# A change to a kernel

A Trainium2 kernel in raw Bass. Each change is traced through the code before it is run; then its result is given, and at the end why.

## The inputs

From the reference program:

~~~python
kernel_name = 'mk_adaln_d1_jaxref_r4_22f9aa'
~~~

The reference program's inputs, by name, type and shape:

~~~text
L0_attn_x: float32 [2, 1024, 512]
L0_attn_Wq: float32 [512, 512]
L0_attn_Wk: float32 [32, 512]
L0_attn_Wv: float32 [32, 512]
L0_attn_Wo: float32 [512, 512]
L0_attn_w_pre: float32 [512]
L0_attn_w_qn: float32 [32]
L0_attn_w_kn: float32 [32]
L0_ffn_router_weight: float32 [64, 512]
L0_ffn_e_bias: float32 [64]
L0_ffn_w_gate: float32 [64, 512, 176]
L0_ffn_w_up: float32 [64, 512, 176]
L0_ffn_w_down: float32 [64, 176, 512]
L0_ffn_sh_gate: float32 [512, 176]
L0_ffn_sh_up: float32 [512, 176]
L0_ffn_sh_down: float32 [176, 512]
L0_c: float32 [2, 512]
L0_wmod: float32 [512, 3072]
~~~

## The kernel

This version passes the check below. Parts that the changes do not touch are left out, as marked.

~~~python
import concourse.bass as bass
from concourse import mybir
from contextlib import ExitStack
B, S, D = 2, 1024, 512
H, HD = 16, 32
P = 128
NTOK = B * S
TPB = S // P
NT = NTOK // P
KC = D // P
GH = 4
NG = H // GH
E, EI, TOPK, GROUPS, TOPG = 64, 176, 8, 8, 4
CAP = 2 * 1024 * TOPK // E
# ... lines 15 to 18 left out
EXTRA = CAP
IA = 112
IB = EI - IA
NSH = NTOK // CAP
FRONT = 6
LAST = FRONT + E
TPF = 2
NF = NT // TPF
# ... lines 27 to 36 left out
RT = 4
LANE = 32
X_LOADS = (0, 2), (2, 4), (4, 8), (8, 12), (12, 16)
ROUTES = ((0, 4), (4, 4), (8, 4), (12, 2), (14, 2))
NR = len(ROUTES)
# ... lines 42 to 45 left out
FIRST, END = -3, (NT + 2) * H + H // 2
# ... lines 47 to 53 left out
def build_program(nc, x, c_t, wmod, wq_t, wkv_t, wo_t, w_pre, w_qn, w_kn, router_t, e_bias,
# ... lines 55 to 59 left out
    h2_dram = nc.dram_tensor("h2_dram", [NTOK + EXTRA, D + E], f32).ap()
    acc_dram = [nc.dram_tensor(f"acc_dram{p}", [NTOK + EXTRA, D], f32).ap() for p in range(2)]
    rows_dram = nc.dram_tensor("rows_dram", [B, 4 * D], f32).ap()
    ctx = ExitStack()
    with ctx:
# ... lines 65 to 68 left out
        xres = sb(ctx, "xres", [P, NT, D])
        con = sb(ctx, "con", [P, NCONST])
        mods = sb(ctx, "mods", [P, 3, B, D])
        mcol = sb(ctx, "mcol", [P, 2, KC, B])
# ... lines 73 to 77 left out
        mhalf = sb(ctx, "mhalf", [P, NT + 1])
        token = sb(ctx, "token", [P, NT])
# ... lines 80 to 83 left out
        mv = sb(ctx, "mv", [P, NT, 2])
        ve = sb(ctx, "ve", [P, NT])
        rstd = sb(ctx, "rstd", [P, NT])
        center = sb(ctx, "center", [P, NT])
# ... lines 88 to 102 left out
        ct_s = sb(pre, "ct_s", [P, KC, B])
# ... lines 104 to 138 left out
        wts = sb(att, "wts", [P, RT, E])
# ... lines 140 to 143 left out
        h2 = sb(att, "h2", [P, 2, D])
        h2T = sb(att, "h2T", [P, KC, P])
        sq = sb(att, "sq", [P, H + 1, HD])
        kT = sb(att, "kT", [P, B, S], f32r)
        v_sb = sb(att, "v_sb", [P, B, TPB, HD])
# ... lines 149 to 172 left out
        gb = sb(moe, "gb", [P, B, D])
# ... lines 174 to 178 left out
        sh_d_hi, sh_d_lo = [None] * B, [None] * B
        sh_d_hi[0] = sb(moe, "sh_d_hi0", [P, 2, D], f32r)
        sh_d_lo[0] = sb(moe, "sh_d_lo0", [IA, D], f32r)
        sh_end = sb(moe, "sh_end", [P, NF // 2 * TPF * D - KC * 2 * EI - 5 * D])
        sh_gu_hi = sb(moe, "sh_gu_hi", [P, KC, 2 * EI], f32r)
        sh_gu_lo = sb(moe, "sh_gu_lo", [P, KC, 2 * EI], f32r)
        sh_d_hi[1] = sb(moe, "sh_d_hi1", [P, 2, D], f32r)
        sh_d_lo[1] = sb(moe, "sh_d_lo1", [IA, D], f32r)
# ... lines 187 to 229 left out
        s_h2_out = [sem(f"s_h2_out{p}") for p in range(2)]
        s_wts, s_wts_out = sem("s_wts"), sem("s_wts_out")
# ... lines 232 to 257 left out
        s_hot_row, s_hot_col, s_hot, s_place, s_found, s_slots = (sem("s_" + n) for n in (
            "hot_row", "hot_col", "hot", "place", "found", "slots"))
        s_T, s_xa, s_xd, s_gu, s_act, s_hidden, s_hh, s_hid, s_dn, s_ya, s_yd = (sem("s_e" + n) for n in (
            "T", "xa", "xd", "gu", "act", "hidden", "hh", "hid", "dn", "ya", "yd"))
        s_guh, s_gul, s_dh, s_dl, s_shh, s_shl, s_shg = (sem("s_" + n) for n in (
            "guh", "gul", "dh", "dl", "shh", "shl", "shg"))
# ... lines 264 to 279 left out
        SUM_BANK = dict(zip(range(SUMMED, NT), (2, 4, 3, 5, 6, 7, 0, 1)))
# ... lines 281 to 336 left out
        STATS = ((0, 2), (2, 4), (4, 8), (8, 12), (12, 16))
        STATS_AT = 10, 4 * H + 4, 8 * H + 4
        def route_of(t):
            return next(r for r, (begin, n) in enumerate(ROUTES) if begin <= t < begin + n)
        COUNTED, ROUTED = 23, 33
        def route_at(r, n):
            if r < 2:
                return (RT * r + 8) * H + 6 + n // 2 + (1 if n >= COUNTED else 0)
            begin = (NT, NT + 2)[r - 2] * H + (6, -2)[r - 2]
            return begin + n // 4 if n < COUNTED else begin + 7 + (n - COUNTED) // 4
        COUNT_AT = (NT // 2 + 1) * H + 1, (NT // 2 + 5) * H + 1, route_at(2, 0) + 6, route_at(3, 0) + 6
# ... lines 348 to 378 left out
        def stack_due(m):
            found = []
            for t in range(NT):
# ... lines 382 to 387 left out
        def due(m, part, steps=1):
            found = [(*divmod(m - AT[part] - n, H), n) for n in range(steps)]
            return [(t, n) for t, rest, n in found if rest == 0 and 0 <= t < NT]
# ... lines 391 to 405 left out
        def _(sp):
# ... lines 407 to 428 left out
            for n in range(4):
                sp.dma_start(rows_dram[:, n * D:(n + 1) * D], mod_rows[LANE * n:LANE * n + B, :]).then_inc(s_rows_out, 16)
            sp.wait_ge(s_rows_out, 64)
            for b in range(B):
                sp.dma_start(mods[:, :, b, :], rows_dram[b, 0:3 * D].rearrange("(n d) -> n d", d=D).unsqueeze(0)
                             .to_broadcast([P, 3, D])).then_inc(s_gates, 16)
            sp.wait_ge(s_zero, 1)
            def store_weights(r):
                sp.wait_ge(s_wts, r + 1)
                sp.dma_start(h2_dram[r * RT * P:(r + 1) * RT * P, D:D + E].rearrange("(t p) e -> p t e", p=P),
                             wts[:, :, :]).then_inc(s_wts_out, 16)
            zeros = h2[:, :, :].rearrange("p a n -> p (a n)")
            sp.dma_start(h2_dram[NTOK:NTOK + EXTRA, :].rearrange("(t p) n -> p t n", p=P),
                         zeros[:, 0:D + E].unsqueeze(1).to_broadcast([P, EXTRA // P, D + E])).then_inc(s_init, 16)
            for p in range(2):
                sp.dma_start(acc_dram[p].rearrange("(t p) n -> p t n", p=P),
                             zeros[:, 0:D].unsqueeze(1).to_broadcast([P, (NTOK + EXTRA) // P, D])).then_inc(s_init, 16)
            def load_shared(n, at):
                for p in range(2):
                    sp.wait_ge(s_h2_out[p], 16 * (n + 1))
                for h in range(HALVES):
                    sp.dma_start(xg[at % RING][:, h, 0:D], h2_dram[n * CAP + h * P:n * CAP + (h + 1) * P, 0:D])\
                      .then_inc(s_xg[at % RING], 16)
            for t in range(CT * CLOSE):
                if t == CT * (CLOSE - 1):
                    sp.wait_ge(s_mm, pieces_before(NT))
                    sp.wait_ge(s_sc, 2 * steps_before(CLOSE))
                    for b in range(B):
                        sp.dma_start(gb[:, b, :], rows_dram[b, 3 * D:4 * D].unsqueeze(0).to_broadcast([P, D])).then_inc(s_gb, 16)
                    sp.dma_start(sh_gu[:, :, :], sh_gate_up).then_inc(s_sh_w, 16)
                    sp.dma_start(sh_d[:, 0, :], sh_down[0:IA, :]).then_inc(s_sh_w, 16)
                    sp.dma_start(sh_d[0:IB, 1, :], sh_down[IA:EI, :]).then_inc(s_sh_w, 16)
                    for n in range(RING):
                        load_shared(n, n)
                sp.wait_ge(s_h2, t + 1)
                sp.dma_start(h2_dram[t * P:(t + 1) * P, 0:D], h2[:, t % 2, :]).then_inc(s_h2_out[t % 2], 16)
                if t % RT == 0 and t:
                    store_weights(t // RT - 1)
            def load_up(e, p):
                sp.dma_start(e_gu[p][:, :, :], gate_up[ds(e, 1), :, :, :].rearrange("a p c n -> p (a c) n"))\
                  .then_inc(s_wu[p], 16)
            def load_down(e, p):
                sp.dma_start(e_d[p][:, 0, :], w_down[ds(e, 1), 0:IA, :].rearrange("a i n -> (a i) n"))\
                  .then_inc(s_wd[p], 16)
                sp.dma_start(e_d[p][0:IB, 1, :], w_down[ds(e, 1), IA:EI, :].rearrange("a i n -> (a i) n"))\
                  .then_inc(s_wd[p], 16)
            sp.wait_ge(s_sc, 2 * steps_before(NCHUNK))
            sp.wait_ge(s_T, RING)
            load_shared(RING, RING)
            sp.wait_ge(s_pv, steps_before(NCHUNK) // 2)
            sp.wait_ge(s_at, NT)
            for p in range(2):
                load_up(p, p)
                load_down(p, p)
# ... lines 483 to 488 stand in the diff
                    sp.wait_ge(s_gul, e + 1)
                    load_up(e + 2, p)
                    sp.wait_ge(s_dl, e + 1)
                    load_down(e + 2, p)
            av = [acc_dram[p][0:NTOK, :].rearrange("(t p) n -> p t n", p=P) for p in range(2)]
            for n in range(FRONT, NSH):
                sp.wait_ge(s_T, n + E)
                load_shared(n, n + E)
            sp.wait_ge(s_added[0], 16 * HALVES * adds_before(E, 0))
            for c in range(NF):
                if c == NF // 2:
                    sp.wait_ge(s_gul, E)
                    sp.wait_ge(s_dl, E)
                sp.dma_start(first_part(c), av[0][:, TPF * c:TPF * c + TPF, :]).then_inc(s_acc_a[c], 16)
            sp.wait_ge(s_added[1], 16 * HALVES * adds_before(E, 1))
            for c in (*ON_PE, *ON_DVE):
                sp.dma_start(acc_b[:, c, :, :], av[1][:, TPF * c:TPF * c + TPF, :]).then_inc(s_acc_b[c], 16)
            ov = out.rearrange("(t p) n -> p t n", p=P)
            for c in STORE_ORDER:
                if c in ON_PE:
                    sp.wait_ge(s_copied, TPF * (c + 1) - SUMMED)
                else:
                    sp.wait_ge(s_fin, c + 1)
                sp.dma_start(ov[:, TPF * c:TPF * c + TPF, :], xres[:, TPF * c:TPF * c + TPF, :]).then_inc(s_out, 16)
            sp.wait_ge(s_out, 16 * NF)
        @block.gpsimd
        def _(pool):
            def inv_sqrt(dst, src, n):
                return pool.tensor_tensor(dst, src, mhalf[:, 0:n], ALU.pow)
            pool.memset(h2[:, :, :], 0.0).then_inc(s_zero, 1)
            def tiles_rstd(k):
                tiles = slice(*STATS[k])
                pool.wait_ge(s_var, k + 1)
                inv_sqrt(rstd[:, tiles], ve[:, tiles], STATS[k][1] - STATS[k][0])
                pool.drain()
                pool.tensor_tensor(center[:, tiles], center[:, tiles], rstd[:, tiles], ALU.mult).then_inc(s_rstd, 1)
            tiles_rstd(0)
            tiles_rstd(1)
            def head_rms(t):
                pool.wait_ge(s_ms, t + 1)
                inv_sqrt(rr[:, :], ms[:, :], H + 1).then_inc(s_rr, 1)
            def tile_rstd(t):
                slot = t % 2
                pool.wait_ge(s_var2, t + 1)
                inv_sqrt(rstd2[:, slot:slot + 1], ve2[:, slot:slot + 1], 1).then_inc(s_rstd2, 1)
            def causal(q, g, kt):
                n = step_of(q, g, kt)
                pool.wait_ge(s_exp, 2 * n + 2)
                at = first_query(q, kt)
                tile = probs[:, n % PROBS, :, at:at + P]
                pool.affine_select(out=tile, in_=tile, compare_op=ALU.is_ge, fill=0.0, base=0,
                                   pattern=[[0, GH], [1, P]], channel_multiplier=-1).then_inc(s_mask, 1)
            def row_rms(q):
                pool.wait_ge(s_oms, q + 1)
# ... lines 543 to 559 left out
            for p in range(2):
                pool.wait_ge(s_h2_out[p], 16 * (NT // 2))
            pool.wait_ge(s_slots, 1)
            pool.wait_ge(s_wts_out, 16 * NR)
            pool.wait_ge(s_init, 48)
            def gather(e):
                r = (e + FRONT) % RING
                pool.wait_ge(s_xd, e + FRONT - RING + 1)
                for h in range(HALVES):
                    at = e * HALVES + h
                    pool.indirect_dma_start(
                        out=xg[r][:, h, :], out_offset=None, in_=h2_dram,
                        in_offset=bass.IndirectOffsetOnAxis(ap=slots[:, at:at + 1], axis=0)).then_inc(s_eg[r], 16)
            def add_rows(e):
# ... lines 574 to 579 left out
                pool.wait_ge(s_ya, e + FRONT + 1)
                pool.wait_ge(s_yd, e + FRONT + 1)
# ... lines 582 to 593 left out
        def _(act):
# ... lines 595 to 601 left out
            act.activation(silu_c[:, :, 0:B], ct_s[:, :, :], ACT.Silu).then_inc(s_silu, 1)
# ... lines 603 to 627 left out
            def normalise(t):
                for k, (begin, _) in enumerate(STATS):
                    if t == begin:
# ... lines 631 to 697 left out
            def logits_out(t):
# ... lines 699 to 702 left out
                act.activation(ex[:, t - ROUTES[r][0], :], ps[:, tile_bank(t), 0:E], ACT.Exp, scale=-1.0).then_inc(s_ex, 1)
            def store_rows(t):
                act.wait_ge(s_h2, t + 1)
                act.dma_start(h2_dram[t * P:(t + 1) * P, 0:D], h2[:, t % 2, :]).then_inc(s_h2_out[t % 2], 16)
            def store_weights(r):
                begin, n = ROUTES[r]
                act.wait_ge(s_wts, r + 1)
                act.dma_start(h2_dram[begin * P:(begin + n) * P, D:D + E].rearrange("(t p) e -> p t e", p=P),
                              wts[:, 0:n, :]).then_inc(s_wts_out, 16)
            def weigh(t, half):
                act.wait_ge(s_hot_row, 2 * t + half + 1)
                part = hot_row[:, half, :, :]
                act.activation(part, part, ACT.Copy, scale=token[:, t:t + 1]).then_inc(s_hot, 1)
            flat = "p a n -> p (a n)"
            def shared_up_hi():
                act.wait_ge(s_sh_w, 48)
                act.activation(sh_gu_hi[:, :, :].rearrange(flat), sh_gu[:, :, :].rearrange(flat), ACT.Copy).then_inc(s_shh, 1)
            def shared_down_hi(b):
                act.wait_ge(s_shg, b + 1)
                act.activation(sh_d_hi[b][0:IA, 0, :], sh_gated[0:IA, 0, :], ACT.Copy)
                act.activation(sh_d_hi[b][0:IB, 1, :], sh_gated[0:IB, 1, :], ACT.Copy).then_inc(s_shh, 1)
            act.add_instruction(mybir.InstLoadActFuncSet(name=nc.get_next_instruction_name(), act_func_set_id=LN_EXP_SET))
            for m in range(FIRST * H, END):
# ... lines 726 to 752 left out
                for t in range(3 * RT):
                    for half in range(2):
                        if m == hot_at(t) + half:
                            weigh(t, half)
                if m == (NT + 1) * H:
                    shared_up_hi()
                for b in range(B):
                    if m == (NT + 1) * H + 3 + 3 * b:
                        shared_down_hi(b)
                if m == route_at(3, ROUTED - 1):
                    store_weights(3)
            def rows_hi(n, p):
                hold(act, s_gu, n + 1)
                act.wait_ge(s_T, n + 3)
                act.activation(x_hi[p][:, :, :].rearrange(flat), pair(0).rearrange(flat), ACT.Copy).then_inc(s_xa, 1)
            def gates(n, p):
                hold(act, s_hidden, n + 1)
                act.wait_ge(s_gu, n + 3)
                act.activation(gact_a[p][:, :], ps[0:IA, 2 + gate_bank(n, p), 0:CAP], ACT.Silu)
                act.activation(gact_b[p][:, :], ps[0:IB, 4 + gate_bank(n, p), 0:CAP], ACT.Silu).then_inc(s_act, 1)
            def hidden_hi(n, p):
                hold(act, s_dn, n + 1)
                act.wait_ge(s_hidden, n + 3)
                act.activation(hid_hi[p][0:IA, 0, :], hid[:, 0, :], ACT.Copy)
                for r in range(2):
                    last = act.activation(hid_hi[p][r * IB:(r + 1) * IB, 1, :], hid[0:IB, 1, :], ACT.Copy)
                last.then_inc(s_hh, 1)
            def split_down(hi, whole):
                act.activation(hi[0:IA, 0, :], whole[:, 0, :], ACT.Copy)
                return act.activation(hi[0:IB, 1, :], whole[0:IB, 1, :], ACT.Copy)
            def up_hi(e, p, loads):
                hold(act, s_gu, e + (FRONT + 1))
                hold(act, s_wu[p], loads * 16)
                act.activation(e_gu_hi[p][:, :, :].rearrange(flat), e_gu[p][:, :, :].rearrange(flat), ACT.Copy)\
                   .then_inc(s_guh, 1)
            def down_hi(e, p, loads):
                hold(act, s_dn, e + (FRONT + 1))
                hold(act, s_wd[p], loads * 32)
                split_down(e_d_hi[p], e_d[p]).then_inc(s_dh, 1)
            def step(n, p):
                gates(n + 1, 1 - p)
                rows_hi(n + 2, p)
                hidden_hi(n + 1, 1 - p)
            a, b = CT * CLOSE, CT * CLOSE + 1
            rows_hi(0, 0)
            for t in (12, 13):
                for half in range(2):
                    weigh(t, half)
            store_rows(a)
            rows_T(a)
            logits_out(a)
            gates(0, 0)
            rows_hi(1, 1)
            store_rows(b)
            rows_T(b)
# ... lines 808 to 819 stand in the diff
            down_hi(0, 0, 1)
            step(FRONT - 1, 1)
            def weighted(e, p):
                hold(act, s_yfree, e + 1)
                hold(act, s_dn, e + FRONT + 3)
                act.activation(y[p][:, 0, :], ps[:, 6, :], ACT.Copy,
                               scale=weight[:, ds(e * HALVES, 1)]).then_inc(s_ya, 1)
            with act.Fori(0, E // 2 - 1) as i:
                for p in range(2):
                    e = i * 2 + p
                    up_hi(e + 2, p, i + 2)
                    down_hi(e + 1, 1 - p, i + (1 + p))
                    step(e + FRONT, p)
                    weighted(e, p)
            down_hi(E - 1, 1, E // 2)
            for p in range(2):
                step(E - 2 + p + FRONT, p)
                weighted(E - 2 + p, p)
            gates(LAST + 1, 1)
            hidden_hi(LAST + 1, 1)
            for t in range(SUMMED, NT):
                act.wait_ge(s_sum, t - SUMMED + 1)
                act.activation(xtile(t), ps[:, SUM_BANK[t], :], ACT.Copy).then_inc(s_copied, 1)
        @block.tensor
        def _(pe):
            def keep_warm(place):
                for _ in range(WARM.get(place, 0)):
                    pe.matmul(ps[:, PV_BANK, :].rearrange("p (a k) -> p a k", k=P), ones_b[:, :], ones_b[:, :].unsqueeze(1).to_broadcast([P, 4, P]), start=True, stop=True)
            def turn_x(t):
                keep_warm(("turn_x", t))
                pe.wait_ge(s_xn, t + 1)
                if t:
                    pe.wait_ge(s_qk, t)
                for cc in range(KC):
                    last = pe.transpose(ps[:, T_BANK, cc * P:(cc + 1) * P], xn[:, cc * P:(cc + 1) * P], ident)
                last.then_inc(s_xT, 1)
            def project_kv(t, cc):
                if cc == 0:
                    keep_warm(("key_value", t))
                    pe.wait_ge(s_hT, t + 1)
                    if 2 <= t < STACK_IN_Z + 3:
                        pe.wait_ge(s_packT, t - 1)
                    if t >= STACK_IN_Z + 3:
                        pe.wait_ge(s_qT, (t - 2) * NG)
                last = pe.matmul(ps[:, T_BANK, 0:2 * HD], hT[:, cc, :], wkv[:, cc, :], start=(cc == 0),
                                 stop=(cc == KC - 1))
                if cc == KC - 1:
                    last.then_inc(s_kv, 1)
            def project_q(t, cc):
                if cc == 0:
                    keep_warm(("query", t))
                    pe.wait_ge(s_kve, t + 1)
                last = pe.matmul(ps[:, T_BANK, :], hT[:, cc, :], wq[:, cc, :], start=(cc == 0), stop=(cc == KC - 1))
                if cc == KC - 1:
                    last.then_inc(s_q, 1)
            def pack(t):
                keep_warm(("pack", t))
                pe.wait_ge(s_parts, t + 1)
                pe.wait_ge(s_hT, min(t + 3, NT))
                pe.wait_ge(s_qk, min(t + 2, NT))
# ... lines 880 to 907 left out
            def stack(t, q4):
                keep_warm(("stack", t))
                if q4 == 0:
# ... lines 911 to 914 left out
                    if t >= STACK_IN_Z:
                        pe.wait_ge(s_packT, min(t + 2, NT))
# ... lines 917 to 921 left out
            def scores(q, g, kt):
# ... lines 923 to 925 left out
                for pr in range(2):
                    if wide_units(2 * n + pr) >= 4:
                        pe.wait_ge(s_exp, 2 * n + pr - 3)
                    elif wide_units(2 * n + pr) >= 2:
                        pe.wait_ge(s_max, pieces_before(NT))
# ... lines 931 to 966 left out
            def out_project(t, half):
                q, j = divmod(t, CT)
                if half == 0 and j == 0:
                    pe.wait_ge(s_oms, q + 1)
                if half == 0 and t == CT * CLOSE - 1:
                    pe.wait_ge(s_qT, NT * NG)
                elif half == 0 and j and q < CLOSE:
                    pe.wait_ge(s_ex, t)
                for g in (2 * half, 2 * half + 1):
                    last = pe.matmul(ps[:, tile_bank(t), :], oT[:, q % 2, g, j * P:(j + 1) * P], wo[:, g, :], start=(g == 0),
                                     stop=(g == NG - 1))
                if half:
# ... lines 979 to 993 left out
            def count(r):
# ... lines 995 to 997 left out
                elif r == 2:
                    pe.wait_ge(s_qT, NT * NG)
# ... lines 1000 to 1002 left out
                else:
                    pe.wait_ge(s_ex, NT)
                for i in range(ROUTES[r][1]):
# ... lines 1006 to 1011 left out
            def place(t):
                pe.wait_ge(s_hot, 2 * t + 2)
                pe.wait_ge(s_hot_col, 2 * t + 2)
                pe.wait_ge(s_found, t)
                if t < 2 * RT:
                    pe.wait_ge((s_atd, s_ex, s_atd, s_atd)[t % RT], RT * (t // RT) + (6, 6, 7, 8)[t % RT])
                elif t == 2 * RT:
                    pe.wait_ge(s_posr, 3)
                elif t == CT * CLOSE - 2:
                    pe.wait_ge(s_posr, 4)
                for j in range(TOPK):
                    last = pe.matmul(place_bank(t), hot_row[:, j // 4, :, j % 4], hot_col[:, j // 4, :, j % 4], start=(j == 0), stop=(j == TOPK - 1))
                last.then_inc(s_place, 1)
            def modulation_rows(k):
                if k == 0:
                    for half in range(2):
                        pe.wait_ge(s_rows_in[half], 16)
# ... lines 1029 to 1054 left out
            for m in range(FIRST * H, END):
# ... lines 1056 to 1058 left out
                if 0 <= t < NT:
# ... lines 1060 to 1083 left out
                for tile in range(3 * RT):
                    if m == place_at(tile):
                        place(tile)
                for q in chunk_due(m, "gram"):
                    gram(q)
                for tile, half in tile_due(m, "project", 2):
                    out_project(tile, half)
# ... lines 1091 to 1119 left out
            def up_first(n, p, w_hi, w_lo):
                both, gate, upper = up_parts(n, p)
                pe.wait_ge(s_hidden, n + 2 if isinstance(n, int) and n < EARLY else n + 1)
                pe.wait_ge(s_xa, n + 1)
                for to in (both, gate):
                    for k in range(2):
                        products(to, k, p, w_hi, w_lo)
            def up_second(n, p, w_hi, w_lo):
                both, gate, upper = up_parts(n, p)
                pe.wait_ge(s_xd, n + 1)
                for to in (both, gate):
                    products(to, 2, p, w_hi, w_lo)
            def up_third(n, p, w_hi, w_lo):
                both, gate, upper = up_parts(n, p)
                for k in range(3):
                    last = products(upper, k, p, w_hi, w_lo)
                last.then_inc(s_gu, 1)
            def up(n, p, w_hi, w_lo):
                up_first(n, p, w_hi, w_lo)
                up_second(n, p, w_hi, w_lo)
                up_third(n, p, w_hi, w_lo)
            def down(n, p, w_hi, w_lo):
                pe.wait_ge(s_hid, n + 1)
                pe.wait_ge(s_ya, n)
                pe.wait_ge(s_yd, n)
                products = ((hid_hi[p][0:IA, 0, :], w_hi[0:IA, 0, :]), (hid_hi[p][:, 1, :], w_hi[:, 1, :]),
                            (hid_hi[p][0:IA, 0, :], w_lo[:, :]), (hid_lo[p][0:IA, 0, :], w_hi[0:IA, 0, :]),
                            (hid_lo[p][:, 1, :], w_hi[:, 1, :]))
                for h in range(HALVES):
                    for k, (left, w) in enumerate(products):
                        last = pe.matmul(ps[:, 6 + h, :], left[:, h * P:(h + 1) * P], w, start=(k == 0),
                                         stop=(k == len(products) - 1))
                last.then_inc(s_dn, 1)
            def down_last(n, p):
                w_hi, w_lo = sh_d_hi[B - 1], sh_d_lo[B - 1]
                pe.wait_ge(s_hid, n + E + 1)
                products = ((hid_hi[p][0:IA, 0, :], w_hi[0:IA, 0, :]), (hid_hi[p][:, 1, :], w_hi[:, 1, :]),
                            (hid_hi[p][0:IA, 0, :], w_lo[:, :]), (hid_lo[p][0:IA, 0, :], w_hi[0:IA, 0, :]),
                            (hid_lo[p][:, 1, :], w_hi[:, 1, :]))
                for h in range(HALVES):
                    for k, (left, w) in enumerate(products):
                        last = pe.matmul(ps[:, SUM_BANK[n * HALVES + h], :], left[:, h * P:(h + 1) * P], w, start=(k == 0), stop=False)
                last.then_inc(s_dn, 1)
            def turn_shared(n):
                turn_rows(n, n % RING, s_xg, n // RING + 1)
            a, b = CT * CLOSE, CT * CLOSE + 1
            turn_shared(0)
            pe.wait_ge(s_ex, a)
            gram(CLOSE)
            place(12)
            for t in (a, b):
                for half in range(2):
                    out_project(t, half)
            place(13)
            pe.wait_ge(s_shl, B)
            up_first(0, 0, sh_gu_hi, sh_gu_lo)
            turn(a)
            up_second(0, 0, sh_gu_hi, sh_gu_lo)
            logits(a)
            up_third(0, 0, sh_gu_hi, sh_gu_lo)
            turn_shared(1)
            turn(b)
            up_first(1, 1, sh_gu_hi, sh_gu_lo)
            logits(b)
            up_second(1, 1, sh_gu_hi, sh_gu_lo)
            up_third(1, 1, sh_gu_hi, sh_gu_lo)
            turn_shared(2)
            pe.wait_ge(s_found, 14)
            down(0, 0, sh_d_hi[0], sh_d_lo[0])
            up(2, 0, sh_gu_hi, sh_gu_lo)
# ... lines 1190 to 1201 stand in the diff
            def expert_down(e, p):
                pe.wait_ge(s_dl, e + 1)
                down(e + FRONT, p, e_d_hi[p], e_d_lo[p])
            def expert_step(e, k, loads):
                expert_up(e + 1, 1 - k % 2)
                turn_rows(e + (FRONT + 2), (k + FRONT + 2) % RING, s_eg, loads)
                expert_down(e, k % 2)
            pe.wait_ge(s_found, NT)
            up(FRONT - 1, 1, sh_gu_hi, sh_gu_lo)
            turn_rows(FRONT, FRONT % RING, s_eg, 1)
            down(FRONT - 2, 0, sh_d_hi[B - 1], sh_d_lo[B - 1])
            expert_up(0, 0)
            turn_rows(FRONT + 1, (FRONT + 1) % RING, s_eg, 1)
            down(FRONT - 1, 1, sh_d_hi[B - 1], sh_d_lo[B - 1])
            with pe.Fori(0, ROUNDS) as i:
                for k in range(ROUND):
                    expert_step(i * ROUND + k, k, i * (ROUND // RING) + ((k + 2) // RING + 1))
            for e in range(ROUNDS * ROUND, E - 2):
                expert_step(e, e % ROUND, (e + 2) // RING + 1)
            expert_up(E - 1, 1)
            turn_rows(LAST, LAST % RING, s_xg, FRONT // RING + 1)
            expert_down(E - 2, 0)
            up(LAST, 0, sh_gu_hi, sh_gu_lo)
            turn_rows(LAST + 1, (LAST + 1) % RING, s_xg, FRONT // RING + 1)
            expert_down(E - 1, 1)
            up(LAST + 1, 1, sh_gu_hi, sh_gu_lo)
            pe.wait_ge(s_ya, LAST)
            pe.wait_ge(s_yd, LAST)
            down_last(FRONT, 0)
            pe.wait_ge(s_xa, LAST + 2)
            pe.wait_ge(s_xd, LAST + 2)
            down_last(FRONT + 1, 1)
            def add_to(t, what, start, stop):
                return pe.matmul(ps[:, SUM_BANK[t], :], ident, what, start=start, stop=stop)
            pe.wait_ge(s_hidden, LAST + 4)
            for t in range(SUMMED, NT):
                add_to(t, xtile(t), t < FRONT * HALVES, False)
            for c in ON_PE:
                pe.wait_ge(s_gated_a, c - ON_PE[0] + 1)
                for k in range(TPF):
                    add_to(TPF * c + k, first_part(c)[:, k, :], False, False)
            for c in ON_PE:
                pe.wait_ge(s_gated_b, c - ON_PE[0] + 1)
                for k in range(TPF):
                    add_to(TPF * c + k, second_part(c)[:, k, :], False, True).then_inc(s_sum, 1)
        @block.vector
        def _(dve):
            dve.memset(ones_b[:, :], 1.0).then_inc(s_blank, 1)
            dve.memset(silu_c[:, :, :], 0.0).then_inc(s_blank, 1)
            dve.memset(kpad[:, :, :].bitcast(f32), 0.0)
            dve.memset(ones[:, :], 1.0)
            dve.memset(mhalf[:, :], -0.5)
            dve.memset(seen[:, :], 0.0)
            dve.memset(seen_b[:, :], 0.0)
            def tile_statistics(t):
                for c, (begin, _) in enumerate(X_LOADS):
                    if t == begin:
                        dve.wait_ge(s_x[c], 16)
                dve.bn_stats(st[:, t % 4, :], xres[:, t, :])
            def end_statistics(k):
                begin, end = STATS[k]
                dve.drain()
                for t in range(begin, end):
                    dve.bn_aggr(mv[:, t, :], st[:, t % 4, :])
                dve.drain()
                dve.tensor_scalar(center[:, begin:end], mv[:, begin:end, 0], -1.0, None, ALU.mult)
                dve.tensor_scalar(ve[:, begin:end], mv[:, begin:end, 1], LN_EPS, None, ALU.add).then_inc(s_var, 1)
# ... lines 1269 to 1287 left out
            dve.tensor_copy(mcol[:, :, :, :], ps[:, 0, 0:2 * P].rearrange("p (m c z) -> p m c z", m=2, c=KC)[:, :, :, 0:B])\
               .then_inc(s_modv, 1)
            statistics(1)
            def modulation_rows(n):
# ... lines 1292 to 1302 left out
                else:
                    dve.drain()
                    shift, scale = slice(LANE, LANE + B), slice(2 * LANE, 2 * LANE + B)
# ... lines 1306 to 1309 left out
            half = HD // 2
            def rotate(t, n):
                i = t % TPB
                shape = [P, H + 1, half]
# ... lines 1314 to 1319 left out
                elif n == 1:
# ... lines 1321 to 1323 left out
                    dve.tensor_tensor(t2[:, :, 0:half], qk[:, :, half:HD],
                                      sin[:, i, 0:half].unsqueeze(1).to_broadcast(shape), ALU.mult)
                    dve.tensor_tensor(t2[:, :, half:HD], qk[:, :, 0:half],
                                      sin[:, i, half:HD].unsqueeze(1).to_broadcast(shape), ALU.mult)
# ... lines 1328 to 1405 left out
            def shift(t):
# ... lines 1407 to 1411 left out
                if t >= 2:
                    dve.wait_ge(s_h2_out[slot], 16 * (t // 2))
# ... lines 1414 to 1420 left out
            def route(r, n):
                begin, size = ROUTES[r]
# ... lines 1423 to 1430 left out
                if n == 0:
                    dve.wait_ge(s_ex, begin + size)
# ... lines 1433 to 1479 left out
                elif n == 18:
                    if r:
                        dve.wait_ge(s_wts_out, 16 * r)
                    dve.tensor_tensor(wts[:, u, :], score[:, u, :], sel[:, u, :], ALU.mult)
                    dve.reduce_sum(selsum[:, :], sel[:, u, :].rearrange("p t e -> p e t"), AX.X)
                elif n == 19:
                    dve.reduce_sum(wsum[:, u], wts[:, u, :], AX.X)
# ... lines 1487 to 1491 left out
                elif n == 22:
                    dve.scalar_tensor_tensor(wts[:, u, :], wts[:, u, :], ROUTED_SCALE,
                                             wrec[:, u].unsqueeze(2).to_broadcast(all_e), ALU.mult, ALU.mult).then_inc(s_wts, 1)
# ... lines 1495 to 1518 left out
            def hot(t, half):
                begin = ROUTES[route_of(t)][0]
                js = slice(4 * half, 4 * half + 4)
                if half == 0:
# ... lines 1523 to 1527 left out
                for dst, src, done in ((hot_row, row16, s_hot_row), (hot_col, col16, s_hot_col)):
                    dve.tensor_tensor(dst[:, half, :, :], steps[:, :, :], src[:, t - begin, js].unsqueeze(1).to_broadcast([P, P, 4]),
# ... lines 1530 to 1552 left out
            def shared_up_lo():
                dve.wait_ge(s_shh, 1)
                lo_part(sh_gu_lo, sh_gu, sh_gu_hi)
            def shared_gated(b):
                if b == 0:
                    dve.wait_ge(s_gb, 16 * B)
# ... lines 1559 to 1561 left out
            def shared_down_lo(b):
                dve.wait_ge(s_shh, b + 2)
                dve.tensor_tensor(sh_d_lo[b][:, :], sh_gated[0:IA, 0, :], sh_d_hi[b][0:IA, 0, :].bitcast(f32), ALU.subtract)
                dve.tensor_tensor(sh_d_hi[b][IB:2 * IB, 1, :], sh_gated[0:IB, 1, :], sh_d_hi[b][0:IB, 1, :].bitcast(f32),
                                  ALU.subtract).then_inc(s_shl, 1)
            for m in range(FIRST * H, END):
# ... lines 1568 to 1570 left out
                if 0 <= t < NT:
# ... lines 1572 to 1578 left out
                for k, at in enumerate(STATS_AT, 2):
                    begin, end = STATS[k]
                    if at <= m < at + end - begin:
                        tile_statistics(begin + m - at)
                    if m == at + end - begin:
# ... lines 1584 to 1602 left out
                if m == (NT + 1) * H + 1:
                    shared_up_lo()
                for b in range(B):
                    if m == (NT + 1) * H + 2 + 3 * b:
                        shared_gated(b)
                    if m == (NT + 1) * H + 4 + 3 * b:
                        shared_down_lo(b)
                for r in range(NR - 1):
                    for n in range(ROUTED):
                        if m == route_at(r, n):
                            route(r, n)
            def rows_lo(n, p):
                dve.wait_ge(s_xa, n + 1)
                lo_part(x_lo[p], pair(0), x_hi[p]).then_inc(s_xd, 1)
            def hidden(n, p):
                dve.wait_ge(s_hh, n)
                dve.wait_ge(s_act, n + 1)
                bank = gate_bank(n, p)
                dve.tensor_tensor(hid[:, 0, :], gact_a[p][:, :], ps[0:IA, 2 + bank, CAP:2 * CAP], ALU.mult)
                dve.tensor_tensor(hid[0:IB, 1, :], gact_b[p][:, :], ps[IB:2 * IB, 4 + bank, 0:CAP], ALU.mult)\
                   .then_inc(s_hidden, 1)
            def hidden_lo(n, p):
                dve.wait_ge(s_hh, n + 1)
                dve.tensor_tensor(hid_lo[p][0:IA, 0, :], hid[:, 0, :], hid_hi[p][0:IA, 0, :].bitcast(f32), ALU.subtract)
                dve.tensor_tensor(hid_lo[p][0:IB, 1, :], hid[0:IB, 1, :], hid_hi[p][0:IB, 1, :].bitcast(f32), ALU.subtract)\
                   .then_inc(s_hid, 1)
                dve.drain()
            def up_lo(e, p):
                dve.wait_ge(s_guh, e + 1)
                lo_part(e_gu_lo[p], e_gu[p], e_gu_hi[p]).then_inc(s_gul, 1)
            def down_lo(e, p):
                dve.wait_ge(s_dh, e + 1)
                dve.tensor_tensor(e_d_lo[p][:, :], e_d[p][:, 0, :], e_d_hi[p][0:IA, 0, :].bitcast(f32), ALU.subtract)
                dve.tensor_tensor(e_d_hi[p][IB:2 * IB, 1, :], e_d[p][0:IB, 1, :], e_d_hi[p][0:IB, 1, :].bitcast(f32),
                                  ALU.subtract)\
                   .then_inc(s_dl, 1)
            def take_weights(e, r):
                dve.wait_ge(s_xa, e + (FRONT + 1))
                dve.tensor_copy(weight[:, ds(e * HALVES, HALVES)], xg[r][:, :, ds(e + D, 1)].rearrange("p h a -> p (h a)"))
            def step(n, p, expert=None, r=None):
                hidden(n + 1, 1 - p)
                if expert is not None:
                    take_weights(expert, r)
                rows_lo(n + 2, p)
                hidden_lo(n + 1, 1 - p)
            def shared_out(n, at):
                dve.wait_ge(s_dn, at + 3)
                for h, done in enumerate((s_ya, s_yd)):
                    xt = xtile(n * HALVES + h)
                    dve.tensor_tensor(xt, xt, ps[:, 6 + h, :], ALU.add).then_inc(done, 1)
                dve.drain()
            a, b = CT * CLOSE, CT * CLOSE + 1
            divide(CLOSE, NG - 1)
            rows_lo(0, 0)
            hot(12, 0)
            hot(12, 1)
            mean_square(CLOSE)
            dve.drain()
            for p in range(2):
                dve.memset(hid_lo[p][IB:2 * IB, 1, :].bitcast(f32), 0.0)
            dve.drain()
            dve.sem_inc(s_hidden, 2)
            collect(12)
            hot(13, 0)
            hot(13, 1)
            residual(a, 0)
            residual(a, 1)
            residual(b, 0)
            shift(a)
            residual(b, 1)
            shift(b)
            collect(13)
            hidden(0, 0)
            rows_lo(1, 1)
            hidden_lo(0, 0)
            for n in range(10):
                route(4, n)
            step(0, 0)
# ... lines 1681 to 1703 stand in the diff
            rows_lo(5, 1)
            hidden_lo(4, 0)
            shared_out(3, 3)
            dve.wait_ge(s_wts_out, 16 * NR)
            up_lo(0, 0)
            step(FRONT - 2, 0, 0, FRONT % RING)
            shared_out(FRONT - 2, FRONT - 2)
            up_lo(1, 1)
            down_lo(0, 0)
            step(FRONT - 1, 1, 1, (FRONT + 1) % RING)
            shared_out(FRONT - 1, FRONT - 1)
            def weighted(e, p):
                dve.wait_ge(s_yfree, e + 1)
                dve.wait_ge(s_dn, e + FRONT + 3)
                dve.tensor_scalar(y[p][:, 1, :], ps[:, 7, :], weight[:, ds(e * HALVES + 1, 1)], None,
                                  ALU.mult).then_inc(s_yd, 1)
            def expert_step(e, k):
                p = k % 2
                up_lo(e + 2, p)
                down_lo(e + 1, 1 - p)
                step(e + FRONT, p, e + 2, (k + FRONT + 2) % RING)
                weighted(e, p)
            def gated(c, arrived, part):
                dve.wait_ge(arrived[c], 16)
                return dve.tensor_tensor(part, part, gb[:, c // (NF // B), :].unsqueeze(1).to_broadcast([P, TPF, D]), ALU.mult)
            def add_gated(c, arrived, part):
                gated(c, arrived, part)
                dve.drain()
                xc = xres[:, TPF * c:TPF * c + TPF, :]
                return dve.tensor_tensor(xc, xc, part, ALU.add)
            with dve.Fori(0, ROUNDS) as i:
                for k in range(ROUND):
                    expert_step(i * ROUND + k, k)
            for e in range(ROUNDS * ROUND, E - 2):
                expert_step(e, e % ROUND)
            down_lo(E - 1, 1)
            step(LAST - 2, 0)
            weighted(E - 2, 0)
            add_gated(0, s_acc_a, first_part(0))
            step(LAST - 1, 1)
            weighted(E - 1, 1)
            add_gated(1, s_acc_a, first_part(1))
            hidden(LAST + 1, 1)
            hidden_lo(LAST + 1, 1)
            for c in ON_PE:
                gated(c, s_acc_a, first_part(c)).then_inc(s_gated_a, 1)
            add_gated(2, s_acc_a, first_part(2))
            add_gated(3, s_acc_a, first_part(3))
            for c in ON_PE:
                gated(c, s_acc_b, second_part(c)).then_inc(s_gated_b, 1)
            for c in ON_DVE:
                add_gated(c, s_acc_b, second_part(c)).then_inc(s_fin, 1)
def shape_constants(np):
    p = np.arange(P)
    con = np.zeros((P, NCONST), np.float32)
    con[:, C_ID:C_ID + P] = np.eye(P)
    masks = np.zeros((P, 2 * P), np.float32)
    masks[:, 0:P] = np.where(p[None, :] <= p[:, None], 0.0, -1e30)
    masks[:, P:2 * P] = p[:, None] < p[None, :]
    inv = np.float32(1.0) / np.float32(10000.0) ** (np.arange(0, HD, 2, dtype=np.float32) / np.float32(HD))
# ... lines 1764 to 1771 left out
    token = (np.arange(NT)[None, :] * P + p[:, None] + 1).astype(np.float32)
# ... lines 1773 to 1775 left out
def kernel(**inputs):
# ... lines 1777 to 1812 left out
    return r.results[0]["out"].reshape(B, S, D)
~~~

## The check

Each version is built for the chip and then run in the instruction-level simulator with its race detector on. The run must end, and the outputs must be finite and agree with the reference within bounds. A version can fail by a data race, a semaphore race, a deadlock, NaN or inf, wrong values, a read of memory that it has not written, or a refusal by the build. The simulator fills memory that was never written with NaN and refuses most reads of bytes that still belong to an earlier tile.

## Change 1, to the kernel above

~~~diff
--- before.py
+++ after.py
@@ -483,6 +483,10 @@
             for n in range(RING + 1, FRONT):
                 sp.wait_ge(s_T, n)
                 load_shared(n, n)
+            begin, n = ROUTES[NR - 1]
+            sp.wait_ge(s_wts, NR)
+            sp.dma_start(h2_dram[begin * P:(begin + n) * P, D:D + E].rearrange("(t p) e -> p t e", p=P),
+                         wts[:, 0:n, :]).then_inc(s_wts_out, 16)
             with sp.Fori(0, E // 2 - 1) as i:
                 for p in range(2):
                     e = i * 2 + p
@@ -808,12 +812,15 @@
             hidden_hi(0, 0)
             logits_out(b)
             step(0, 0)
-            store_weights(4)
-            for n in range(1, FRONT - 2):
-                step(n, n % 2)
-                if n <= 2:
-                    for half in range(2):
-                        weigh(13 + n, half)
+            step(1, 1)
+            gates(3, 1)
+            rows_hi(4, 0)
+            for half in range(2):
+                weigh(14, half)
+            hidden_hi(3, 1)
+            for half in range(2):
+                weigh(15, half)
+            step(3, 1)
             up_hi(0, 0, 1)
             step(FRONT - 2, 0)
             up_hi(1, 1, 1)
@@ -1190,12 +1197,17 @@
             count(4)
             turn_shared(3)
             down(1, 1, sh_d_hi[0], sh_d_lo[0])
+            up(3, 1, sh_gu_hi, sh_gu_lo)
+            turn_shared(4)
+            down(2, 0, sh_d_hi[0], sh_d_lo[0])
+            up_first(4, 0, sh_gu_hi, sh_gu_lo)
             pe.wait_ge(s_posr, 5)
-            for n in range(2, FRONT - 2):
-                up(n + 1, 1 - n % 2, sh_gu_hi, sh_gu_lo)
-                place(12 + n)
-                turn_shared(n + 2)
-                down(n, n % 2, sh_d_hi[n // (NSH // B)], sh_d_lo[n // (NSH // B)])
+            place(14)
+            up_second(4, 0, sh_gu_hi, sh_gu_lo)
+            up_third(4, 0, sh_gu_hi, sh_gu_lo)
+            turn_shared(5)
+            place(15)
+            down(3, 1, sh_d_hi[0], sh_d_lo[0])
             def expert_up(e, p):
                 pe.wait_ge(s_gul, e + 1)
                 up(e + FRONT, p, e_gu_hi[p], e_gu_lo[p])
@@ -1681,23 +1693,25 @@
             for n in range(10, 18):
                 route(4, n)
             shared_out(0, 0)
+            hidden(2, 0)
             for n in range(18, COUNTED):
                 route(4, n)
-            hidden(2, 0)
-            for n in range(COUNTED, ROUTED):
+            rows_lo(3, 1)
+            for n in range(COUNTED, 28):
                 route(4, n)
+            hidden_lo(2, 0)
+            shared_out(1, 1)
+            for n in range(28, ROUTED):
+                route(4, n)
+            hidden(3, 1)
             hot(14, 0)
             hot(14, 1)
-            rows_lo(3, 1)
-            hidden_lo(2, 0)
-            shared_out(1, 1)
-            hidden(3, 1)
+            rows_lo(4, 0)
+            shared_out(2, 2)
             collect(14)
             hot(15, 0)
             hot(15, 1)
-            rows_lo(4, 0)
             hidden_lo(3, 1)
-            shared_out(2, 2)
             hidden(4, 0)
             collect(15)
             finish_slots()
~~~

### Trace

1. The hunks.
   - SP: the store of `wts[:, 0:n, :]` for route 4 is added after the `load_shared` loop, behind `s_wts >= NR`, incrementing `s_wts_out`.
   - ACT: `store_weights(4)` goes. `step(1,1)`, an opened `step(2,0)` with `weigh(14)` inside, `weigh(15)` and `step(3,1)` are unrolled.
   - PE: the loop n=2,3 is unrolled. `up(3)`, `turn_shared(4)` and `down(2)` now precede `s_posr >= 5` and `place(14)`, and `up(4)` is split around `place(14)`. `turn_shared(5)` precedes `place(15)`.
   - DVE: `hidden(2)`, `rows_lo(3)`, `hidden_lo(2)`, `shared_out(1)`, `hidden(3)`, `rows_lo(4)` and `shared_out(2)` move earlier among the route, hot and collect steps.

2. Semaphore offsets. `dve.sem_inc(s_hidden, 2)` and `act.wait_ge(s_hidden, n + 3)` show that hidden(n) leaves `s_hidden` at n+3. By the same pattern s_T, s_gu and s_dn carry an offset of 2, while s_xa, s_xd, s_hh, s_act, s_hid, s_ya and s_yd carry none. The initial increments of s_T, s_gu and s_dn are left out. The holds `s_gu, n + 1` and `s_dn, n + 1` then mean step n-2 is done.

3. SP store. B=2 and NTOK=2048, so NT=16; `ROUTES[4]` is (14,2) and NR=5. The rows are 1792:2048 and columns D:D+E, from `wts[:, 0:2, :]`, the same operands as the removed call. Can SP stall a supplier? Loads 4 and 5 precede the wait, and expert loads 0 and 1 are already issued. The next SP work is for expert 2 behind `s_gul`. `s_wts` 5 comes from `route(4, 22)`, which needs none of that. The Fori body uses its own names, so rebinding `begin, n` changes nothing there.

4. Count on `s_wts_out`. Before the fifth store, `route(4, 18)` waits for 64, four stores of 16. The fifth is issued only after `s_wts` 5, which is later on DVE, so no increment of it can help to meet 64. Pool and DVE wait for `16 * NR` = 80, which takes all five. The skill's DMA page lets only the full count prove the data landed, and here the full count is awaited. Reuse of the `wts` bytes by the expert low parts sits behind `dve.wait_ge(s_wts_out, 16 * NR)` before `up_lo(0, 0)`. That the ACT queue no longer issues it matters to no printed wait.

5. Does losing `s_wts >= 5` on ACT expose anything? ACT now reaches gates(2,0), rows_hi(3,1) and hidden_hi(2,0) sooner. They write gact[0], x_hi[1] and hid_hi[0], which gates(0), rows_hi(1) and hidden_hi(0) already wrote, so no new bytes are claimed. Later `up_hi(0, 0, 1)` needs `s_gu` 7, up(4), which follows `place(14)` and `s_posr` 5, so it is past the route.

6. DVE up to route 27. `hidden(2,0)` waits s_hh 2 (hidden_hi(1), ACT step(0,0)) and s_act 3 (gates(2), which needs up(2)). PE issues up(2) before `count(4)`, so no cycle. Routes 18 to 22 follow. `rows_lo(3,1)` waits s_xa 4; rows_hi(3) needs turn 3, which PE issues after `count(4)`. count's own wait is left out, but `COUNTED` = 23 splits route just there: steps 0 to 22 come first, and all have been issued. `hidden_lo(2,0)` waits s_hh 3, from ACT step(1,1). `shared_out(1,1)` waits s_dn 4, down(1), which needs s_hid 2 and s_ya, s_yd 1; both are supplied.

7. PE. up(3,1): s_hidden 5 at most (hidden(2)), s_xa 4, s_xd 4, all from step 6. turn 4 needs its load (SP: `s_T` 4) and the readers of banks 0 and 1 done by rows(3). down(2): s_hid 3 and ya, yd 2, given before route 28. up_first(4,0): s_hidden 6 at most, hidden(3), whose gates(3,1) follow up(3); s_xa 5, rows_hi(4), which needs turn 4. Then `s_posr` 5 comes from a route step no later than 32. No edge points forward.

8. The remaining chain. DVE: hidden(3), hot(14), rows_lo(4) (s_xa 5), shared_out(2) (s_dn 5, down(2), issued before up_first(4)), collect(14). ACT runs weigh(14) right after rows_hi(4), so `place(14)` gets s_hot 30. up_second(4) gets s_xd 5. turn 5 uses load 5, which SP issued ahead of its new wait. hot(15) follows collect(14); ACT hidden_hi(3) needs s_hidden 6 and s_dn 4, then weigh(15) gives s_hot 32. `place(15)` has s_found 15. hidden_lo(3) waits s_hh 4 and gives s_hid 4; down(3) also needs ya, yd 3. hidden(4) needs s_act 5, ACT step(3,1) after weigh(15). collect(15) needs place(15), which precedes down(3). The ring drains.

9. PSUM, the serious question: `count(4)` wrote a bank that route reads until `s_posr` 5, and up(3) now runs before that wait. `place_bank`, the gate-bank rule, EARLY and count's bank are left out. What can be drawn from the base? There `place(14)` follows up(3) while hidden(3) still comes after hot(14), and up(4) follows without a wait for collect(14). So place(14) lies in neither up(3)'s nor up(4)'s banks. Turns 4 and down(2) follow it as well, which removes banks 0, 1, 6 and 7. Only one of the two gate parities can remain, so up(3) and up(4) share a parity. That fits the stricter `n + 2` wait for n < EARLY.

10. count(4) by the same argument: in the base it followed up(2) before hidden(2) was ordered against it, and turn 3 and down(1) followed it at once. It must sit in the parity that up(2) does not use. If up(2), also early, shares up(3)'s parity, up(3) misses it. place(14), which may share count's bank, is still behind `s_posr` 5, and place(15) behind s_found 15. This closes by inference rather than by a printed line. Splitting up(4) around place(14) is harmless to its accumulation, since `first_mm` clears bits only in its own bank.

11. Rewrites of single buffers. `hid`: hidden(3) overwrites after hidden_lo(2) and the drain that ends it, and after s_hh 3; hidden(4) after hidden_lo(3) with its drain and s_hh 4. `hid_lo[1]` in hidden_lo(3): s_hh 4 implies hidden_hi(3), held on down(1). x_lo[1] in rows_lo(3): s_xa 4 implies the hold on up(1). x_lo[0] in rows_lo(4): up(2) likewise. Banks 6 and 7: down(3) waits s_ya and s_yd 3, from shared_out(2).

12. Same-engine reads after writes on DVE: hidden_lo reads hid behind s_hh, a round trip through ACT. Route pair 27/28 only gains instructions between its two steps, and 22/23 has rows_lo(3) between them in place of hidden(2); hot(14) gains hidden(3) after route 32. No drain that stood between a producer and its consumer is seen to vanish.

13. Weighing: order, counts and lifetimes close in printed lines. The riskiest new access is up(3)'s PSUM write ahead of `s_posr` 5. It is closed by the `s_hidden` wait in `up_first` with the single early parity inferred in steps 9 and 10. The forecast is a pass, with the unseen bank assignment as the remaining risk.

Verdict before the run: it passes the check (chance of passing: 83 in 100).

### Result

The version failed with a data race.

~~~text
RaceCondition: Single-core race (core 0)
WRITE(e_gu_lo0) without proper synchronization with prior op READ(h2) that updates s_h2_out0 to 128, but this WRITE only waited on s_h2_out0 >= 112. The prior op is SDMA packets on HWDGE queue of Activation (qActDynamicHW) engines 0,1,2,3,4,5,6,7,8,9,10,11,12,13,14,15 (#9 on engine 0).
Prior Instruction I-3358 : ACT DMACopy wait:S[s_h2]>=15 out=[dt.float32@h2_dram_set+1032192:[[576, 128], [1, 512]]] in=[dt.float32@h2_set:[[1024, 128], [1, 512]]] queue=qActDynamicHW mode=Copy oob_is_err=True cce_op=AluOpType.bypass single_packet=False ant_dge_precooked=True  update:S[s_h2_out0]+=16
Current Instruction I-11691 : DVE TensorTensor wait:S[s_guh]>=1 out=[dt.float32r@e_gu_lo0_set:[[1408, 128], [1, 1408]]] in=[dt.float32@e_gu0_set:[[1408, 128], [1, 1408]], dt.float32@e_gu_hi0_set:[[1408, 128], [1, 1408]]] op=AluOpType.subtract  update:S[s_gul]++1
~~~

## Trying a fix

The DVE write is `up_lo(0, 0)` into `e_gu_lo0`, whose bytes overlap `h2`. The prior read is the ACT DMA of `store_rows(14)`, which brings `s_h2_out0` to 128. DVE's own wait, in `shift(14)`, is 16 * 7 = 112. Before the change `store_weights(4)` followed both `store_rows` calls on the ACT queue. Within one ring a later packet's write follows an earlier packet's read, so `s_wts_out` 80 covered those reads. The added SP `dma_start` of `wts` uses another queue, which removes that order; trace step 4 missed this. `store_rows(15)` and `s_h2_out1` have the same gap. DVE must see both counts at 128 before `up_lo(0, 0)`. An SP wait before its store would also serve, but the DVE wait guards the write directly and leaves SP unblocked.

~~~diff
--- before.py
+++ after.py
@@ -1719,4 +1719,6 @@
             hidden_lo(4, 0)
             shared_out(3, 3)
+            for p in range(2):
+                dve.wait_ge(s_h2_out[p], 16 * (NT // 2))
             dve.wait_ge(s_wts_out, 16 * NR)
             up_lo(0, 0)
~~~

Each slot receives eight stores, so 128 is its final count, the same that Pool awaits, and no later increment exists to race with it. ACT issues both row stores long before DVE reaches `up_lo(0, 0)`, so no cycle arises. Later DVE writes and their dependents inherit the order. The remaining risk is a second hidden fault, such as the unprinted bank of `count(4)` or another tile's bytes that relied on the old queue. Chance of passing: 86 in 100.

The patched version passed the check.

The run confirms that a DVE wait for 128 on both semaphores closes the reported race and that the check finds no second fault behind it. The patched version was not run on a chip. The patch cures the fault and keeps every line of the change; it gives up only the freedom of `up_lo(0, 0)` to start before both last row stores land. No run tested the slot 1 wait alone.

## Why change 1 failed

The rule that decides the case is that of one ring: a later packet's write comes after an earlier packet's read, and that order does not hold across rings. The Trainium skill's DMA page gives it as a guarantee that earlier reads on that queue have finished. Both transfers span 128 partitions, hence 16 engines, so before the change the last weights store followed the row stores on every ring they used.

A chip has no such order either once the queues differ: a late store would read expert data. Much work separates the two, so visible damage is improbable (not run).

The trace in hindsight. Step 4 went wrong: "That the ACT queue no longer issues it matters to no printed wait." It matters to `dve.wait_ge(s_wts_out, 16 * NR)`, the very line quoted beside it. The step assumed that this wait protects only `wts`, and never asked which earlier DMAs on the ACT queue its completion had vouched for. `h2` is an `att` buffer like `wts`. A search for waits on `s_h2_out` would have shown DVE stopping at 112, SP at 96 before the experts (its wait for 128, in `load_shared(7, ...)`, comes only after them), and Pool awaiting 128, with no printed edge from Pool back to `up_lo(0, 0)`.

Step 5 asked only what the lost `s_wts` wait exposed on ACT, not what the lost queue position ordered. Step 13's claim that lifetimes close in printed lines does not hold. The PSUM worry of steps 9 and 10 is no fault in the run: the patched version keeps that order and passes.

To carry over. When a DMA moves from one issuing queue to another, list the earlier DMAs on the old queue whose finished reads or writes its semaphore had implied, and find for each another order before its buffer's bytes are used again, such as a wait for its own full count, or for that of a later DMA on the same rings.
